# Transformer layer: decay-weighted attention and gated feed-forward over eight batches

A Trainium2 kernel in raw Bass, and a series of changes to it. Each change is traced through the code, then its result is given.

The kernel runs eleven phases, `p` from -2 to 8, of 32 slots each; one phase prepares batch `p + 1`, attends batch `p` and finishes batch `p - 1`. In every attention slot PE forms a pair of score tiles, DVE corrects the diagonal blocks, PE adds the negated row maxima, ACT takes the exponential, and in every second one PE accumulates the weighted values in `o_acc`. The phases' other matrix products, apart from the row scores in `rowscore`, go one at a time through the PSUM bank `work` as numbered jobs: PE raises `job_done`, the engine that empties the bank raises `job_read`, and PE starts a job only after the one before it has been read. ACT, DVE and Pool share the normalisations and the gating, and the sync engine loads `x`, spills the bfloat16 parts of q and k and loads them back as matmul operands. Counting semaphores alone order the engines, each wait naming the total for its phase and slot.

## The inputs

The reference program's inputs, by name, type and shape:

~~~text
L0_attn_x: float32 [8, 512, 128]
L0_attn_W_q: float32 [128, 128]
L0_attn_W_k: float32 [128, 128]
L0_attn_W_v: float32 [128, 128]
L0_attn_W_o: float32 [128, 128]
L0_attn_W_down_kv: float32 [128, 32]
L0_attn_W_up_k: float32 [32, 128]
L0_attn_W_up_v: float32 [32, 128]
L0_ffn_w_gate: int32 [384, 128]
L0_ffn_w_up: int32 [384, 128]
L0_ffn_w_down: int32 [128, 384]
~~~

## The kernel

This version passes the check below.

~~~python
from contextlib import ExitStack
import concourse.bass as bass
from concourse import mybir
F32 = mybir.dt.float32
BF16 = mybir.dt.bfloat16
I32 = mybir.dt.int32
ALU = mybir.AluOpType
ACT = mybir.ActivationFunctionType
B, S, D = 8, 512, 128
H, HD, DL = 16, 8, 32
HID = 384
P = 128
T = S // P
J = HID // P
HG = 4
NG = H // HG
SLOTS = 2 * T * NG
GS = SLOTS // NG
DECAY = 0.01
SCORE_SCALE = 1.0 / float(D) ** 0.5
DEQUANT = 1.0 / 127.0
EPS = 1e-5
Q_PART = (0, 0, 0, 1, 1, 2)
K_PART = (0, 1, 2, 0, 1, 0)
ROWS = HD * len(Q_PART)
MAX_ROW = 2 * ROWS
ALL_ROWS = MAX_ROW + 3
TWO_ONES = 0x3F803F80
QA, QB, KA, KB = range(4)
PRE = ((0, "xT", 0), (1, "q", 0), (3, "k", 0), (7, "v", 0), (27.5, "maxT", 4))
ATT = ((3.5, "maxT", 1), (11.5, "maxT", 2), (19.5, "maxT", 3), (10, "oT", 0), (18, "oT", 1), (26, "oT", 2))
POST = ((2, "oT", 3), (4, "aT", 0), (5, "y", 0), (12, "x1T", 0), (13, "gate", 0), (15, "gate", 1), (17, "up", 0),
        (19, "gate", 2), (21, "up", 1), (23, "up", 2),
        (24, "down", 0), (25, "down", 1), (27, "down", 2), (29, "down", 3))
LEAD = 12
MAX_TILES = 2
def started(n):
    return max(n, 0) if isinstance(n, int) else n
def runs(p):
    if not isinstance(p, int):
        return True, True, True
    return 0 <= p + 1 < B, 0 <= p < B, p >= 1
def normalises(p):
    return not isinstance(p, int) or p + 2 < B
def jobs(p):
    pre, att, post = runs(p)
    return sorted(((PRE if pre else ()) + (ATT if att else ()) + (POST if post else ())), key=lambda job: job[0])
def jobs_of(p, n):
    return [(kind, i) for slot, kind, i in jobs(p) if slot == n]
def job_number(p, kind, i=0):
    def whole(n):
        return min(n, B) if isinstance(n, int) else n
    before = len(PRE) * whole(p + 1) + len(ATT) * started(p) + len(POST) * started(p - 1)
    return before + [(k, m) for _, k, m in jobs(p)].index((kind, i)) + 1
def max_tiles(p, n):
    g, first = (n + LEAD) // GS, (n + LEAD) % GS * MAX_TILES
    pre, att, _ = runs(p)
    if not (pre if g >= NG else att):
        return g, ()
    return g, range(first, first + MAX_TILES)
def wait(eng, sem, n):
    if isinstance(n, int) and n <= 0:
        return
    eng.wait_ge(sem, n)
def sandwich(nc, x, w_q, w_k, w_v, w_o, w_dkv, w_uk, w_uv, w_gate, w_up, w_down, out):
    with ExitStack() as ctx:
        def sb(name, shape, dt=F32):
            return ctx.enter_context(nc.sbuf_tensor(name, shape, dt))
        def psum(name, shape):
            return ctx.enter_context(nc.psum_tensor(name, shape, F32))
        def sem(name):
            return ctx.enter_context(nc.semaphore(name))
        spill = nc.dram_tensor("qk_parts", (4, 3, P, S), BF16, kind="Internal").ap()
        score = psum("score", [P, 2, 2, S])
        rowscore = psum("rowscore", [P, 2, S])
        o_acc = psum("o_acc", [P, S])
        work = psum("work", [P, S])
        q_op = [sb(f"q_op{i}", [P, H, S], BF16) for i in range(2)]
        ka_op = [sb(f"ka_op{i}", [P, H, S], BF16) for i in range(2)]
        kb_op = [sb(f"kb_op{i}", [P, H, S], BF16) for i in range(2)]
        v_op = [sb(f"v_op{i}", [P, T, H, 32]) for i in range(2)]
        probs = sb("probs", [P, 4, 2, S])
        forms = sb("forms", [P, 4, S])
        parts = sb("parts", [P, 3, 4, S], BF16)
        qk = sb("qk", [P, 2, S])
        x_in = sb("x_in", [P, T, D])
        x_res = sb("x_res", [P, T, D])
        xn = sb("xn", [P, T, D])
        xn_t = sb("xn_t", [P, S])
        o_sb = sb("o_sb", [P, S])
        attn = sb("attn", [P, T, D])
        yn = sb("yn", [P, T, D])
        x1 = sb("x1", [P, T, D])
        x1n, x1n_t = x_res, xn_t
        gates = sb("gates", [P, 2, S])
        th = sb("th", [P, 2, S])
        attn_t = th[:, 0]
        hid = sb("hid", [P, J, S])
        row_max = sb("row_max", [P, 2, HG * T])
        max_junk = sb("max_junk", [P, 2, S], BF16)
        neg_max = sb("neg_max", [HG * T, 3, P], BF16)
        max_rest = sb("max_rest", [HG * T, P])
        den = sb("den", [P, T, HG])
        stats = [sb(f"stats{i}", [P, T, 6]) for i in range(4)]
        moments = [sb(f"moments{i}", [P, T, 2]) for i in range(4)]
        rstd = [sb(f"rstd{i}", [P, T]) for i in range(4)]
        mean_off = [sb(f"mean_off{i}", [P, T]) for i in range(4)]
        ident = sb("ident", [P, P])
        minus_half = sb("minus_half", [P, T])
        grow = sb("grow", [P, 3, S])
        fix_row = sb("fix_row", [P, S + (T - 1) * P])
        fix_key = sb("fix_key", [P, P])
        wq_sb = sb("wq_sb", [P, D])
        wq_raw = attn[:, 0, :]
        wo_sb = sb("wo_sb", [P, D])
        wkv = sb("wkv", [P, 2, D])
        wd_sb = sb("wd_sb", [P, DL])
        wup = sb("wup", [DL, 2, D])
        wkv_sum_t = sb("wkv_sum_t", [P, D])
        lat_t = sb("lat_t", [DL, D])
        wkv_full = sb("wkv_full", [P, 2, D])
        w_int = xn[:, 0:J, :].bitcast(I32), x1n[:, 0:J, :].bitcast(I32), yn[:, 0:J, :].bitcast(I32)
        w_raw = forms[:, 0:3, 0:HID]
        wffn = sb("wffn", [P, 3, J, P])
        x_tiles = x.rearrange("b (t p) d -> b p t d", p=P)
        out_tiles = out.rearrange("b (t p) d -> b p t d", p=P)
        x_loaded, xres_loaded, stored = sem("x_loaded"), sem("xres_loaded"), sem("stored")
        w_loaded, spilled, operands_in, max_in = sem("w_loaded"), sem("spilled"), sem("operands_in"), sem("max_in")
        const_ready, exp_ready, grow_ready = sem("const_ready"), sem("exp_ready"), sem("grow_ready")
        dequantised, sum_ready = sem("dequantised"), sem("sum_ready")
        fold_done, fold_copied = sem("fold_done"), sem("fold_copied")
        turned, turned_copied = sem("turned"), sem("turned_copied")
        op_ones, v_zeroed, v_set = sem("op_ones"), sem("v_zeroed"), sem("v_set")
        job_done, job_read = sem("job_done"), sem("job_read")
        form_ready, part1_ready, rest1_ready = sem("form_ready"), sem("part1_ready"), sem("rest1_ready")
        part2_ready, part3_ready = sem("part2_ready"), sem("part3_ready")
        root_ready = [sem(f"root_ready_{n}") for n in ("x", "y", "x1", "f")]
        scales_ready = [sem(f"scales_ready_{n}") for n in ("x", "y", "x1", "f")]
        normed = [sem(f"normed_{n}") for n in ("x", "y", "x1", "f")]
        tanh_ready, product_ready, silu_ready = sem("tanh_ready"), sem("product_ready"), sem("silu_ready")
        ln_step = [sem(f"ln_step_{n}") for n in ("x", "y", "x1", "f")]
        x1_ready = sem("x1_ready")
        out_ready = sem("out_ready")
        rowscore_ready, rowscore_used = sem("rowscore_ready"), sem("rowscore_used")
        neg1_ready, rest_ready, neg2_ready, neg3_ready = sem("neg1_ready"), sem("rest_ready"), sem("neg2_ready"), sem("neg3_ready")
        score_ready, fixed, shifted = sem("score_ready"), sem("fixed"), sem("shifted")
        exp_done, pv_done, o_copied = sem("exp_done"), sem("pv_done"), sem("o_copied")
        den_ready = sem("den_ready")
        passed = {e: sem(f"passed_{e}") for e in ("sp", "dve", "pool")}
        def wait_alone(eng, name, awaited, n):
            if isinstance(n, int):
                wait(eng, awaited, n)
            else:
                eng.wait_ge(awaited, n).then_inc(passed[name], 1)
        DMAS_IN = 4 * 3
        block = ctx.enter_context(nc.Block())
        def over_phases(phase):
            def engine(eng):
                for p in (-2, -1, 0, 1):
                    phase(eng, p, p % 2)
                with eng.Fori(0, (B - 4) // 2) as i:
                    phase(eng, i * 2 + 2, 0)
                    phase(eng, i * 2 + 3, 1)
                for p in (B - 2, B - 1, B):
                    phase(eng, p, p % 2)
            return engine
        def batch_of(dram, b):
            return dram[bass.ds(b, 1)].rearrange("a p t d -> p (a t) d")
        def sync_phase(sp, p, par):
            pre, att, post = runs(p)
            j = p + 1
            nxt = 1 - par
            def maxima_in(gg):
                op, g = (q_op[par] if gg < NG else q_op[nxt]), gg % NG
                wait_alone(sp, "sp", neg3_ready, NG * p + gg + 1)
                for c in range(3):
                    sp.dma_start(op[MAX_ROW + c:MAX_ROW + c + 1, g * HG:(g + 1) * HG, :]
                                 .rearrange("p h (q t) -> p (h q) t", q=T), neg_max[:, c, :]).then_inc(max_in, 16)
            if post:
                wait_alone(sp, "sp", job_done, job_number(p - 1, "x1T") if not isinstance(p, int) or p > 1 else 0)
                sp.dma_start(x_res[:], batch_of(x_tiles, p - 1)).then_inc(xres_loaded, 16)
            if normalises(p):
                wait_alone(sp, "sp", normed[0], 2 * (j + 1))
                sp.dma_start(x_in[:], batch_of(x_tiles, j + 1)).then_inc(x_loaded, 16)
            if pre:
                wait_alone(sp, "sp", operands_in, 16 * DMAS_IN * j)
            if att:
                maxima_in(1)
            if pre:
                for half in range(2):
                    wait_alone(sp, "sp", part3_ready, 2 * j + half + 1)
                    for form in (2 * half, 2 * half + 1):
                        sp.dma_start(spill[form].rearrange("c p t -> p c t"), parts[:, :, form, :]).then_inc(spilled, 16)
            if att:
                maxima_in(2)
            if pre:
                wait_alone(sp, "sp", shifted, SLOTS * (j - 1))
                wait_alone(sp, "sp", op_ones, 2)
                wait_alone(sp, "sp", spilled, 64 * (j + 1))
                for form in range(4):
                    op = (q_op, q_op, ka_op, kb_op)[form][nxt]
                    row = ROWS if form in (QB, KB) else 0
                    for n in (3, 2, 1):
                        if form in (KA, KB):
                            src = spill[form, 0:n].rearrange("c (d h) t -> (c d) (h t)", d=HD)
                        else:
                            src = spill[form, 3 - n:4 - n].rearrange("c (d h) t -> c d (h t)", d=HD) \
                                .broadcast_to([n, HD, H * S])
                        sp.dma_start(op[row:row + n * HD].rearrange("p h t -> p (h t)"), src).then_inc(operands_in, 16)
                        row += n * HD
            if att:
                maxima_in(3)
            if pre:
                maxima_in(4)
        @block.sync
        def _(sp):
            for dst, src in ((wkv[:, 0, :], w_k), (wkv[:, 1, :], w_v), (wd_sb[:], w_dkv), (wup[:, 0, :], w_uk),
                             (wup[:, 1, :], w_uv), (wq_raw, w_q), (wo_sb[:], w_o),
                             (w_int[0], w_gate.rearrange("(j p) d -> p j d", p=P)),
                             (w_int[1], w_up.rearrange("(j p) d -> p j d", p=P)),
                             (w_int[2], w_down.rearrange("d (j p) -> d j p", p=P))):
                sp.dma_start(dst, src).then_inc(w_loaded, 16)
            over_phases(sync_phase)(sp)
            sp.wait_ge(stored, 16 * B)
            sp.wait_ge(spilled, 16 * 4 * B)
        def pe_phase(pe, p, par):
            pre, att, post = runs(p)
            j, nxt = p + 1, 1 - par
            def scores(n):
                g, kt, pair = n // GS, n % GS // 2, n % 2
                if n == 0:
                    pe.wait_ge(operands_in, 16 * DMAS_IN * (p + 1))
                if n % GS == 0:
                    pe.wait_ge(max_in, 16 * 3 * (p * NG + g + 1))
                wait(pe, exp_done, SLOTS * p + n - 1)
                for i in range(2):
                    h = g * HG + 2 * pair + i
                    keys = slice(P * kt, P * kt + P)
                    bank = score[:, n % 2, i, :]
                    if kt < T - 1:
                        pe.matmul(bank[:, P * kt + P:S], ka_op[par][0:ALL_ROWS, h, keys],
                                  q_op[par][0:ALL_ROWS, h, P * kt + P:S], start=True, stop=True, skip_group_check=True)
                    if kt > 0:
                        pe.matmul(bank[:, 0:P * kt], kb_op[par][0:ALL_ROWS, h, keys],
                                  q_op[par][0:ALL_ROWS, h, 0:P * kt], start=True, stop=True, skip_group_check=True)
                    mm = pe.matmul(bank[:, keys], ka_op[par][0:MAX_ROW, h, keys], q_op[par][0:MAX_ROW, h, keys],
                                   start=True, stop=False, skip_group_check=True)
                mm.then_inc(score_ready, 1)
            def shift(n):
                g, kt, pair = n // GS, n % GS // 2, n % 2
                pe.wait_ge(fixed, SLOTS * p + n + 1)
                keys = slice(P * kt, P * kt + P)
                for i in range(2):
                    h = g * HG + 2 * pair + i
                    mm = pe.matmul(score[:, n % 2, i, keys], ka_op[par][MAX_ROW:ALL_ROWS, h, keys],
                                   q_op[par][MAX_ROW:ALL_ROWS, h, keys], start=False, stop=True, skip_group_check=True)
                mm.then_inc(shifted, 1)
            def row_scores(n):
                gg, tiles = max_tiles(p, n)
                side, g = (par if gg < NG else nxt), gg % NG
                for i in tiles:
                    if i == 0 and g == 0:
                        pe.wait_ge(operands_in, 16 * DMAS_IN * (j + 1))
                    wait(pe, rowscore_used, (NG * p + gg) * HG * T + i - 1)
                    h, qt = g * HG + i // T, i % T
                    pe.matmul(rowscore[:, i % 2, :], q_op[side][0:MAX_ROW, h, P * qt:P * qt + P],
                              ka_op[side][0:MAX_ROW, h, :], start=True, stop=True).then_inc(rowscore_ready, 1)
            def weighted(n):
                g, kt = n // GS, n % GS // 2
                pe.wait_ge(exp_done, SLOTS * p + n + 2)
                if kt == 0:
                    wait(pe, o_copied, NG * p + g)
                for i in range(HG):
                    mm = pe.matmul(o_acc[32 * i:32 * i + 32, :], v_op[par][:, kt, g * HG + i, :],
                                   probs[:, (n + i // 2) % 4, i % 2, :], start=kt == 0, stop=kt == T - 1)
                mm.then_inc(pv_done, 1)
            def weighted_last():
                if not post:
                    return
                pe.wait_ge(exp_done, SLOTS * p)
                for i in range(HG):
                    mm = pe.matmul(o_acc[32 * i:32 * i + 32, :], v_op[nxt][:, T - 1, H - HG + i, :],
                                   probs[:, (SLOTS - 2 + i // 2) % 4, i % 2, :], start=False, stop=True)
                mm.then_inc(pv_done, 1)
            def turn(src):
                for t in range(T):
                    mm = pe.transpose(work[:, P * t:P * t + P], src(t), ident[:])
                return mm
            def job(kind, i):
                wait(pe, job_read, job_number(p, kind, i) - 1)
                if kind == "xT":
                    pe.wait_ge(normed[0], 2 * (j + 1))
                    mm = turn(lambda t: xn[:, t, :])
                elif kind in "qk":
                    w = wq_sb[:] if kind == "q" else wkv_full[:, 0, :]
                    mm = pe.matmul(work[:], w, xn_t[:], start=True, stop=True)
                elif kind == "v":
                    for t in range(T):
                        mm = pe.matmul(work[:, P * t:P * t + P], xn_t[:, P * t:P * t + P], wkv_full[:, 1, :],
                                       start=True, stop=True)
                elif kind == "maxT":
                    pe.wait_ge(rowscore_used, HG * T * (NG * p + i + 1))
                    mm = pe.transpose(work[0:HG * T, 0:P], row_max[:, i % 2, :], ident[:])
                elif kind == "oT":
                    pe.wait_ge(o_copied, NG * (p - 1 if i == 3 else p) + i + 1)
                    mm = turn(lambda t: o_sb[:, P * t:P * t + P])
                elif kind == "aT":
                    mm = turn(lambda t: attn[:, t, :])
                elif kind == "y":
                    for t in range(T):
                        mm = pe.matmul(work[:, P * t:P * t + P], attn_t[:, P * t:P * t + P], wo_sb[:],
                                       start=True, stop=True)
                elif kind == "x1T":
                    pe.wait_ge(normed[2], 2 * p)
                    mm = turn(lambda t: x1n[:, t, :])
                elif kind in ("gate", "up"):
                    mm = pe.matmul(work[:], wffn[:, 0 if kind == "gate" else 1, i, :], x1n_t[:], start=True, stop=True)
                else:
                    for k in range(J):
                        mm = pe.matmul(work[:, 0:P], hid[:, k, P * i:P * i + P], wffn[:, 2, k, :],
                                       start=k == 0, stop=k == J - 1)
                mm.then_inc(job_done, 1)
            if att:
                scores(0)
            row_scores(0)
            for n in range(SLOTS):
                if att and n + 1 < SLOTS:
                    scores(n + 1)
                if att:
                    shift(n)
                for kind, i in jobs_of(p, n):
                    job(kind, i)
                if n == 0:
                    weighted_last()
                elif att and n % 2 == 0:
                    weighted(n - 2)
                if n + 1 < SLOTS:
                    row_scores(n + 1)
                for kind, i in jobs_of(p, n + .5):
                    job(kind, i)
        @block.tensor
        def _(pe):
            pe.wait_ge(const_ready, 1)
            pe.wait_ge(sum_ready, 1)
            pe.transpose(score[:, 0, 0, 0:D], wkv[:, 0, :], ident[:]).then_inc(fold_done, 1)
            pe.wait_ge(fold_copied, 1)
            pe.matmul(score[0:DL, 0, 1, 0:D], wd_sb[:], wkv_sum_t[:], start=True, stop=True).then_inc(fold_done, 1)
            pe.wait_ge(fold_copied, 2)
            for i in range(2):
                mm = pe.matmul(score[:, 0, 0, D * i:D * i + D], lat_t[:], wup[:, i, :], start=True, stop=True)
            mm.then_inc(fold_done, 1)
            for m in range(3):
                pe.wait_ge(dequantised, m + 1)
                for k in range(J):
                    mm = pe.transpose(score[:, 1, m % 2, P * k:P * k + P] if m < 2 else o_acc[:, P * k:P * k + P],
                                      w_raw[:, m, P * k:P * k + P], ident[:])
                mm.then_inc(turned, 1)
            pe.wait_ge(fold_copied, 3)
            pe.wait_ge(turned_copied, 3)
            over_phases(pe_phase)(pe)
        def act_phase(act, p, par):
            pre, att, post = runs(p)
            j, nxt = p + 1, 1 - par
            def norm_apply(src, dst, which, b, half):
                if half == 0:
                    act.wait_ge(scales_ready[which], b + 1)
                for t in (2 * half, 2 * half + 1):
                    ins = nc.scalar.activation(dst[:, t, :], src[:, t, :], ACT.Identity,
                                               scale=rstd[which][:, t:t + 1], bias=mean_off[which][:, t:t + 1])
                ins.then_inc(normed[which], 1)
            def first_part(half):
                f = slice(2 * half, 2 * half + 2)
                act.wait_ge(form_ready, 2 * j + half + 1)
                wait(act, spilled, 64 * j)
                nc.scalar.copy(parts[:, 0, f, :], forms[:, f, :]).then_inc(part1_ready, 1)
            def second_part(half):
                f = slice(2 * half, 2 * half + 2)
                act.wait_ge(rest1_ready, 2 * j + half + 1)
                nc.scalar.copy(parts[:, 1, f, :], forms[:, f, :]).then_inc(part2_ready, 1)
            for n in range(SLOTS):
                if att:
                    act.wait_ge(shifted, SLOTS * p + n + 1)
                    wait(act, pv_done, SLOTS // 2 * p + n // 2 - 1)
                    nc.scalar.activation(probs[:, n % 4], score[:, n % 2], ACT.Exp,
                                         scale=SCORE_SCALE).then_inc(exp_done, 1)
                if (post and n == 0) or (att and n and n % GS == 0):
                    act.wait_ge(pv_done, SLOTS // 2 * p + n // 2)
                    wait(act, job_done, job_number(p, "oT", n // GS - 2) if n > GS else job_number(p, "oT", 3) if n and post
                         else job_number(p - 1, "oT", 2) if post else 0)
                    nc.scalar.copy(o_sb[:], o_acc[:]).then_inc(o_copied, 1)
                for kind, i in jobs_of(p, n):
                    if kind in ("maxT", "oT", "up"):
                        continue
                    act.wait_ge(job_done, job_number(p, kind, i))
                    if kind == "xT":
                        nc.scalar.copy(xn_t[:], work[:]).then_inc(job_read, 1)
                    elif kind in ("q", "k"):
                        nc.scalar.copy(qk[:, 0 if kind == "q" else 1, :], work[:]).then_inc(job_read, 1)
                    elif kind == "v":
                        wait(act, pv_done, SLOTS // 2 * (j - 1))
                        act.wait_ge(v_set, 2)
                        nc.scalar.copy(v_op[nxt][:, :, :, 0:HD],
                                       work[:].rearrange("p (t h d) -> p t h d", t=T, h=H)).then_inc(job_read, 1)
                    elif kind == "aT":
                        nc.scalar.copy(attn_t, work[:]).then_inc(job_read, 1)
                    elif kind == "y":
                        wait(act, out_ready, p - 1)
                        nc.scalar.copy(yn[:].rearrange("p t d -> p (t d)"), work[:]).then_inc(job_read, 1)
                    elif kind == "x1T":
                        nc.scalar.copy(x1n_t[:], work[:]).then_inc(job_read, 1)
                    elif kind == "gate":
                        nc.scalar.copy(gates[:, i % 2], work[:]).then_inc(job_read, 1)
                        act.wait_ge(job_read, job_number(p, kind, i))
                        nc.scalar.activation(th[:, i % 2], gates[:, i % 2], ACT.Tanh, scale=0.5).then_inc(tanh_ready, 1)
                    elif kind == "down":
                        if i == 0:
                            act.wait_ge(x1_ready, p)
                        nc.scalar.copy(yn[:, i, :], work[:, 0:P]).then_inc(job_read, 1)
                if pre:
                    if n == 3:
                        first_part(0)
                    elif n == 5:
                        first_part(1)
                    elif n == 6:
                        second_part(0)
                    elif n == 9:
                        second_part(1)
                if normalises(p):
                    if n in (14, 16):
                        norm_apply(x_in, xn, 0, j + 1, (n - 14) // 2)
                if post:
                    if n in (7, 8):
                        norm_apply(yn, yn, 1, p - 1, n - 7)
                    elif n in (10, 11):
                        norm_apply(x1, x1n, 2, p - 1, n - 10)
                    elif n == 31:
                        norm_apply(yn, yn, 3, p - 1, 0)
                        norm_apply(yn, yn, 3, p - 1, 1)
        @block.scalar
        def _(act):
            act.wait_ge(exp_ready, 3)
            nc.scalar.activation(grow[:, 0, :], grow[:, 0, :], ACT.Exp, scale=-DECAY)
            nc.scalar.activation(grow[:, 2, :], grow[:, 2, :], ACT.Exp, scale=-DECAY)
            nc.scalar.activation(grow[:, 1, :], grow[:, 1, :], ACT.Exp, scale=DECAY)
            nc.scalar.activation(fix_row[:], fix_row[:], ACT.Exp, scale=2 * DECAY)
            nc.scalar.activation(fix_key[:], fix_key[:], ACT.Exp, scale=2 * DECAY).then_inc(grow_ready, 1)
            act.wait_ge(fold_done, 1)
            nc.scalar.copy(wkv_sum_t[:], score[:, 0, 0, 0:D]).then_inc(fold_copied, 1)
            act.wait_ge(fold_done, 2)
            nc.scalar.copy(lat_t[:], score[0:DL, 0, 1, 0:D]).then_inc(fold_copied, 1)
            act.wait_ge(w_loaded, 16 * 10)
            nc.scalar.copy(wq_sb[:].rearrange("p (d h) -> p h d", h=H), wq_raw.rearrange("p (h d) -> p h d", h=H))
            act.wait_ge(fold_done, 3)
            nc.scalar.copy(wkv_full[:, 0, :].rearrange("p (d h) -> p h d", h=H),
                           score[:, 0, 0, 0:D].rearrange("p (h d) -> p h d", h=H))
            nc.scalar.copy(wkv_full[:, 1, :], score[:, 0, 0, D:2 * D]).then_inc(fold_copied, 1)
            for m in range(3):
                act.wait_ge(turned, m + 1)
                src = score[:, 1, m, 0:HID] if m < 2 else o_acc[:, 0:HID]
                nc.scalar.copy(wffn[:, m], src.rearrange("p (j q) -> p j q", j=J)).then_inc(turned_copied, 1)
            over_phases(act_phase)(act)
        def dve_phase(dve, p, par):
            pre, att, post = runs(p)
            j = p + 1
            def norm_sums(src, which, tiles=range(T)):
                for t in tiles:
                    ins = nc.vector.bn_stats(stats[which][:, t, :], src[:, t, :])
                if t == T - 1:
                    ins.then_inc(ln_step[which], 1)
            def norm_moments(which, b):
                step, st, mo = ln_step[which], stats[which], moments[which]
                wait_alone(dve, "dve", step, 3 * b + 1)
                for t in range(T):
                    ins = nc.vector.bn_aggr(mo[:, t, :], st[:, t, :])
                ins.then_inc(step, 1)
                dve.wait_ge(step, 3 * b + 2)
                nc.vector.tensor_scalar(mean_off[which][:], mo[:, :, 0], -1.0, None, ALU.mult)
                nc.vector.tensor_scalar(rstd[which][:], mo[:, :, 1], EPS, None, ALU.add).then_inc(step, 1)
            def fix(n):
                kt = n % GS // 2
                dve.wait_ge(score_ready, SLOTS * p + n + 1)
                block_ = score[:, n % 2, :, P * kt:P * kt + P]
                nc.vector.tensor_tensor(block_, block_, fix_key[:, None, :].broadcast_to([P, 2, P]),
                                        ALU.mult).then_inc(fixed, 1)
            def maximum(n, half):
                gg, tiles = max_tiles(p, n)
                for i in tiles[half:half + 1]:
                    wait_alone(dve, "dve", rowscore_ready, (NG * p + gg) * HG * T + i + 1)
                    first = P * (T - 1 - i % T)
                    nc.vector.tensor_tensor_reduce(out=max_junk[:, i % 2, :], in0=rowscore[:, i % 2, :],
                                                   in1=fix_row[:, first:first + S], scale=1.0, scalar=-3.0e38,
                                                   op0=ALU.mult, op1=ALU.max,
                                                   accum_out=row_max[:, gg % 2, i:i + 1]).then_inc(rowscore_used, 1)
            def heads_out(g, done_groups):
                sums = work[:].rearrange("p (t i c) -> p t i c", t=T, i=HG)
                nc.vector.reciprocal(den[:], sums[:, :, :, HD]).then_inc(den_ready, 1)
                dve.wait_ge(den_ready, done_groups + 1)
                dst = attn[:, :, g * HG * HD:(g + 1) * HG * HD].rearrange("p t (i d) -> p t i d", i=HG)
                nc.vector.tensor_tensor(dst, sums[:, :, :, 0:HD], den[:, :, :, None].broadcast_to([P, T, HG, HD]),
                                        ALU.mult).then_inc(job_read, 1)
            def split_maxima(n):
                for kind, i in jobs_of(p, n - .5):
                    mg = NG * p + i
                    raw = work[0:HG * T, 0:P]
                    dve.wait_ge(job_done, job_number(p, kind, i))
                    wait(dve, max_in, 48 * mg)
                    nc.vector.tensor_scalar(neg_max[:, 0, :], raw, -1.0, None, ALU.mult).then_inc(neg1_ready, 1)
                    dve.wait_ge(neg1_ready, mg + 1)
                    nc.vector.scalar_tensor_tensor(out=max_rest[:], in0=raw, scalar=-1.0, in1=neg_max[:, 0, :],
                                                   op0=ALU.mult, op1=ALU.subtract).then_inc(job_read, 1)
            for n in range(SLOTS):
                if att:
                    fix(n)
                if jobs_of(p, n):
                    split_maxima(n)
                maximum(n, 0)
                if not jobs_of(p, n):
                    split_maxima(n)
                if post and n == 6:
                    dve.wait_ge(job_read, job_number(p, "y"))
                    norm_sums(yn, 1)
                if normalises(p) and n == 8:
                    dve.wait_ge(x_loaded, 16 * (j + 2))
                    norm_sums(x_in, 0)
                if post and n == 9:
                    dve.wait_ge(x1_ready, p)
                    norm_sums(x1, 2)
                if post and n > 0:
                    for kind, i in jobs_of(p, n - 1):
                        if kind == "down":
                            dve.wait_ge(job_read, job_number(p, "down", i))
                            norm_sums(yn, 3, (i,))
                maximum(n, 1)
                if normalises(p) and n == 8:
                    norm_moments(0, j + 1)
                if post and n in (6, 9, 30):
                    norm_moments({6: 1, 9: 2, 30: 3}[n], p - 1)
                for kind, i in jobs_of(p, n):
                    number = job_number(p, kind, i)
                    if kind == "oT":
                        dve.wait_ge(job_done, number)
                        heads_out(i, NG * (p - 1 if i == 3 else p) + i)
                    elif kind == "up":
                        dve.wait_ge(silu_ready, J * (p - 1) + i + 1)
                        dve.wait_ge(job_done, number)
                        nc.vector.tensor_tensor(hid[:, i, :], th[:, i % 2], work[:], ALU.mult).then_inc(job_read, 1)
        @block.vector
        def _(dve):
            dve.wait_ge(w_loaded, 16 * 10)
            nc.vector.tensor_tensor(wkv[:, 0, :], wkv[:, 0, :], wkv[:, 1, :], ALU.add).then_inc(sum_ready, 1)
            for m in range(3):
                nc.vector.tensor_scalar(w_raw[:, m, :].rearrange("p (j d) -> p j d", j=J), w_int[m], DEQUANT,
                                        0.5 if m == 2 else 1.0, ALU.mult, ALU.mult).then_inc(dequantised, 1)
            dve.wait_ge(const_ready, 3)
            nc.vector.tensor_scalar(fix_row[:], fix_row[:], 0.0, None, ALU.min).then_inc(exp_ready, 1)
            nc.vector.tensor_scalar(fix_key[:], fix_key[:], 0.0, None, ALU.min).then_inc(exp_ready, 1)
            for i in range(2):
                nc.vector.memset(ka_op[i][0:MAX_ROW].rearrange("p h t -> p (h t)").bitcast(F32), 0.0)
                nc.vector.memset(kb_op[i][0:MAX_ROW].rearrange("p h t -> p (h t)").bitcast(F32), 0.0)
                for op in (ka_op, kb_op):
                    ins = nc.vector.memset(op[i][MAX_ROW:ALL_ROWS].rearrange("p h t -> p (h t)").bitcast(I32), TWO_ONES)
                ins.then_inc(op_ones, 1)
            dve.wait_ge(grow_ready, 1)
            over_phases(dve_phase)(dve)
        def pool_phase(pool, p, par):
            pre, att, post = runs(p)
            j = p + 1
            def form(half):
                f = slice(2 * half, 2 * half + 2)
                pool.wait_ge(job_read, job_number(p, "k" if half else "q"))
                wait(pool, part3_ready, 2 * j)
                nc.gpsimd.tensor_tensor(forms[:, f, :], qk[:, half:half + 1, :].broadcast_to([P, 2, S]),
                                        grow[:, half and 1 or 0:(half and 1 or 0) + 2, :],
                                        ALU.mult).then_inc(form_ready, 1)
            def rest(half):
                f = slice(2 * half, 2 * half + 2)
                pool.wait_ge(part1_ready, 2 * j + half + 1)
                nc.gpsimd.tensor_tensor(forms[:, f, :], forms[:, f, :], parts[:, 0, f, :],
                                        ALU.subtract).then_inc(rest1_ready, 1)
            def third_part(half):
                f = slice(2 * half, 2 * half + 2)
                pool.wait_ge(part2_ready, 2 * j + half + 1)
                nc.gpsimd.tensor_tensor(parts[:, 2, f, :], forms[:, f, :], parts[:, 1, f, :],
                                        ALU.subtract).then_inc(part3_ready, 1)
            def inverse_root(which, b):
                pool.wait_ge(ln_step[which], 3 * b + 3)
                nc.gpsimd.tensor_tensor(rstd[which][:], rstd[which][:], minus_half[:], ALU.pow).then_inc(root_ready[which], 1)
                pool.wait_ge(root_ready[which], b + 1)
                nc.gpsimd.tensor_tensor(mean_off[which][:], mean_off[which][:], rstd[which][:],
                                        ALU.mult).then_inc(scales_ready[which], 1)
            for n in range(SLOTS):
                for kind, i in jobs_of(p, n - .5):
                    mg = NG * p + i
                    wait_alone(pool, "pool", job_read, job_number(p, kind, i))
                    nc.gpsimd.tensor_copy(neg_max[:, 1, :], max_rest[:]).then_inc(neg2_ready, 1)
                    pool.wait_ge(neg2_ready, mg + 1)
                    nc.gpsimd.tensor_tensor(neg_max[:, 2, :], max_rest[:], neg_max[:, 1, :],
                                            ALU.subtract).then_inc(neg3_ready, 1)
                for kind, i in jobs_of(p, n - 1):
                    if kind == "gate":
                        pool.wait_ge(tanh_ready, J * (p - 1) + i + 1)
                        nc.gpsimd.tensor_tensor(th[:, i % 2], th[:, i % 2], gates[:, i % 2], ALU.mult).then_inc(product_ready, 1)
                        pool.wait_ge(product_ready, J * (p - 1) + i + 1)
                        nc.gpsimd.tensor_tensor(th[:, i % 2], th[:, i % 2], gates[:, i % 2], ALU.add).then_inc(silu_ready, 1)
                if pre and n == 2:
                    form(0)
                if pre and n == 4:
                    form(1)
                if pre and n == 5:
                    rest(0)
                if post and n == 6:
                    inverse_root(1, p - 1)
                if pre and n == 7:
                    rest(1)
                if post and n == 8:
                    pool.wait_ge(xres_loaded, 16 * p)
                    pool.wait_ge(normed[1], 2 * p)
                    wait(pool, stored, 16 * (p - 1))
                    nc.gpsimd.tensor_tensor(x1[:], yn[:], x_res[:], ALU.add).then_inc(x1_ready, 1)
                if pre and n == 9:
                    third_part(0)
                if post and n == 9:
                    inverse_root(2, p - 1)
                if pre and n == 10:
                    third_part(1)
                if normalises(p) and n == 11:
                    inverse_root(0, j + 1)
                if post and n == 30:
                    inverse_root(3, p - 1)
                if post and n == 31:
                    pool.wait_ge(normed[3], 2 * p)
                    nc.gpsimd.tensor_tensor(x1[:], yn[:], x1[:], ALU.add).then_inc(out_ready, 1)
                    pool.wait_ge(out_ready, p)
                    pool.dma_start(batch_of(out_tiles, p - 1), x1[:]).then_inc(stored, 16)
        @block.gpsimd
        def _(pool):
            nc.gpsimd.memset(minus_half[:], -0.5)
            nc.gpsimd.memset(ident[:], 0.0).then_inc(v_zeroed, 1)
            pool.wait_ge(v_zeroed, 1)
            nc.gpsimd.affine_select(out=ident[:], in_=ident[:], compare_op=ALU.not_equal, fill=1.0, base=0,
                                    pattern=[[-1, P]], channel_multiplier=1).then_inc(const_ready, 1)
            nc.gpsimd.iota(fix_row[:], pattern=[[-1, S + (T - 1) * P]], base=(T - 1) * P, channel_multiplier=1,
                           allow_small_or_imprecise_dtypes=True).then_inc(const_ready, 1)
            nc.gpsimd.iota(fix_key[:], pattern=[[1, P]], base=0, channel_multiplier=-1,
                           allow_small_or_imprecise_dtypes=True).then_inc(const_ready, 1)
            nc.gpsimd.iota(grow[:], pattern=[[0, 3], [1, S]], base=-(S // 2), channel_multiplier=0,
                           allow_small_or_imprecise_dtypes=True).then_inc(exp_ready, 1)
            for i in range(2):
                nc.gpsimd.memset(v_op[i][:], 0.0).then_inc(v_zeroed, 1)
                pool.wait_ge(v_zeroed, i + 2)
                nc.gpsimd.memset(v_op[i][:, :, :, HD:HD + 1], 1.0).then_inc(v_set, 1)
            pool.wait_ge(grow_ready, 1)
            pool.wait_ge(turned, 3)
            over_phases(pool_phase)(pool)
INPUTS = ("L0_attn_x", "L0_attn_W_q", "L0_attn_W_k", "L0_attn_W_v", "L0_attn_W_o", "L0_attn_W_down_kv",
          "L0_attn_W_up_k", "L0_attn_W_up_v", "L0_ffn_w_gate", "L0_ffn_w_up", "L0_ffn_w_down")
def kernel(**inputs):
    import numpy as np
    import concourse.bacc as bacc
    from concourse.bass_utils import run_bass_kernel_spmd
    nc = bacc.Bacc("TRN2", target_bir_lowering=False, num_devices=1)
    arrays, args = {}, []
    for name in INPUTS:
        a = np.ascontiguousarray(inputs[name])
        arrays[name] = a
        args.append(nc.dram_tensor(name, a.shape, mybir.dt.from_np(a.dtype), kind="ExternalInput").ap())
    out = nc.dram_tensor("out", (B, S, D), F32, kind="ExternalOutput").ap()
    sandwich(nc, *args, out)
    result = run_bass_kernel_spmd(nc, [arrays], core_ids=[0])
    return result.results[0]["out"]
~~~

## The check

Each version is built for the chip and then run in the instruction-level simulator with its race detector on. The run must end, and the outputs must be finite and agree with the reference within bounds. A version can fail by a data race (a PSUM bank conflict among them), a semaphore race, a deadlock, NaN or inf, wrong values, a read of memory that it has not written, or a refusal by the build. The simulator fills memory that was never written with NaN and refuses most reads of bytes that still belong to an earlier tile.

## Change 1, to the kernel above

~~~diff
--- before.py
+++ after.py
@@ -429,8 +429,9 @@
                     if n in (14, 16):
                         norm_apply(x_in, xn, 0, j + 1, (n - 14) // 2)
                 if post:
-                    if n in (7, 8):
-                        norm_apply(yn, yn, 1, p - 1, n - 7)
+                    if n == 7:
+                        norm_apply(yn, yn, 1, p - 1, 0)
+                        norm_apply(yn, yn, 1, p - 1, 1)
                     elif n in (10, 11):
                         norm_apply(x1, x1n, 2, p - 1, n - 10)
                     elif n == 31:
~~~

The change makes ACT apply both halves of the `yn` normalisation in slot 7, where the second half was applied in slot 8. Two things are to be checked: whether the wait on `scales_ready[1]` made for half 0 also covers the reads of `rstd[1]` and `mean_off[1]` by half 1, and whether `normed[1]` reaches `2 * p` only once all four tiles of `yn` are normalised.

Pool's `inverse_root(1, p - 1)` writes `rstd[1]`, all four columns, raises `root_ready[1]`, waits for it, then writes all four columns of `mean_off[1]` with the batch's only increment of `scales_ready[1]`. ACT's wait for half 0 asks for `b + 1 = p`, so columns 0 to 3 of both are complete. Half 1 follows in ACT's queue. DVE next writes them in slot 6 of the next phase, behind the `job_read` of `y` that ACT raises in slot 5, after both halves. One wait covers all the reads.

Each `norm_apply` call puts one increment on its last activation: tile 1, then tile 3. In phase `p` the count is `2 * p - 1` after tile 1 and `2 * p` after tile 3. The Trainium skill (PSUM — Partial Sum Buffer) calls ACT's queue strict FIFO and says an attached increment fires on completion, so `pool.wait_ge(normed[1], 2 * p)` means four finished tiles. Half 1 carries no wait, so no new wait stands ahead of slot 8's exponential.

Verdict: it passes the check.

Result: the version passed the check.

## Change 2, to the kernel above

~~~diff
--- before.py
+++ after.py
@@ -28,8 +28,8 @@
 TWO_ONES = 0x3F803F80
 QA, QB, KA, KB = range(4)
 PRE = ((0, "xT", 0), (1, "q", 0), (3, "k", 0), (7, "v", 0), (27.5, "maxT", 4))
-ATT = ((3.5, "maxT", 1), (11.5, "maxT", 2), (19.5, "maxT", 3), (10, "oT", 0), (18, "oT", 1), (26, "oT", 2))
-POST = ((2, "oT", 3), (4, "aT", 0), (5, "y", 0), (12, "x1T", 0), (13, "gate", 0), (15, "gate", 1), (17, "up", 0),
+ATT = ((3.5, "maxT", 1), (11.5, "maxT", 2), (19.5, "maxT", 3), (9, "oT", 0), (18, "oT", 1), (26, "oT", 2))
+POST = ((2, "oT", 3), (4, "aT", 0), (5, "y", 0), (13, "x1T", 0), (14, "gate", 0), (15, "gate", 1), (17, "up", 0),
         (19, "gate", 2), (21, "up", 1), (23, "up", 2),
         (24, "down", 0), (25, "down", 1), (27, "down", 2), (29, "down", 3))
 LEAD = 12
@@ -431,8 +431,8 @@
                 if post:
                     if n in (7, 8):
                         norm_apply(yn, yn, 1, p - 1, n - 7)
-                    elif n in (10, 11):
-                        norm_apply(x1, x1n, 2, p - 1, n - 10)
+                    elif n in (11, 12):
+                        norm_apply(x1, x1n, 2, p - 1, n - 11)
                     elif n == 31:
                         norm_apply(yn, yn, 3, p - 1, 0)
                         norm_apply(yn, yn, 3, p - 1, 1)
@@ -522,7 +522,7 @@
                 if normalises(p) and n == 8:
                     dve.wait_ge(x_loaded, 16 * (j + 2))
                     norm_sums(x_in, 0)
-                if post and n == 9:
+                if post and n == 10:
                     dve.wait_ge(x1_ready, p)
                     norm_sums(x1, 2)
                 if post and n > 0:
@@ -533,8 +533,8 @@
                 maximum(n, 1)
                 if normalises(p) and n == 8:
                     norm_moments(0, j + 1)
-                if post and n in (6, 9, 30):
-                    norm_moments({6: 1, 9: 2, 30: 3}[n], p - 1)
+                if post and n in (6, 10, 30):
+                    norm_moments({6: 1, 10: 2, 30: 3}[n], p - 1)
                 for kind, i in jobs_of(p, n):
                     number = job_number(p, kind, i)
                     if kind == "oT":
~~~

The change moves `oT` 0 to slot 9, `x1T` and `gate` 0 one slot later, and the statistics and normalisation of `x1` one slot later. Two things are to be checked: whether `o_sb` holds group 0 when `oT` 0 reads it, and whether Pool's `inverse_root(2, p - 1)`, still in slot 9, can wait on `ln_step[2]` from slot 10 without a circular wait.

ACT copies `o_acc` into `o_sb` in slots 0, 8, 16 and 24, and its slot 8 copy brings `o_copied` to `4p + 1`, the count `oT` 0 awaits. That copy waits for `pv_done` of `16p + 4`, given by `weighted` 0, 2, 4 and 6 in PE slots 2 to 8, all ahead of PE's slot 9. The slot 16 copy waits for the `job_done` of `oT` 0. The job order `v`, `oT` 0, `maxT` 2, `x1T`, `gate` 0 is kept, so group 0 is in place. Slot 12 loses its job, so DVE runs `maximum(12, 0)` before `split_maxima(12)`; PE issues `row_scores(12)` ahead of `maxT` 2, so that order is free of a circle.

Pool's slot 9 wait asks `ln_step[2]` for `3p`, whose last increment DVE gives in slot 10. To get there DVE needs `x1_ready` from Pool slot 8, `oT` 0, which needs ACT slot 8, and `score_ready` for `fix(10)`, which needs the exponential of slot 8. ACT's `second_part(1)` needs Pool slot 7. None of these stands behind Pool's wait. ACT's slot 11 then waits on Pool's slot 9, and `x1T` in slot 13 on ACT's slot 12, so the chain runs one way.

Verdict: it passes the check.

Result: the version passed the check.

## Change 3, to the kernel above

~~~diff
--- before.py
+++ after.py
@@ -282,6 +282,13 @@
                     mm = pe.matmul(o_acc[32 * i:32 * i + 32, :], v_op[nxt][:, T - 1, H - HG + i, :],
                                    probs[:, (SLOTS - 2 + i // 2) % 4, i % 2, :], start=False, stop=True)
                 mm.then_inc(pv_done, 1)
+            def turn_weights():
+                for m in range(3):
+                    pe.wait_ge(dequantised, m + 1)
+                    for k in range(J):
+                        mm = pe.transpose(score[:, 1, m, P * k:P * k + P] if m < 2 else o_acc[:, P * k:P * k + P],
+                                          w_raw[:, m, P * k:P * k + P], ident[:])
+                    mm.then_inc(turned, 1)
             def turn(src):
                 for t in range(T):
                     mm = pe.transpose(work[:, P * t:P * t + P], src(t), ident[:])
@@ -320,6 +327,9 @@
                         mm = pe.matmul(work[:, 0:P], hid[:, k, P * i:P * i + P], wffn[:, 2, k, :],
                                        start=k == 0, stop=k == J - 1)
                 mm.then_inc(job_done, 1)
+            if isinstance(p, int) and p == 0:
+                pe.wait_ge(op_ones, 16 * 4)
+                pe.wait_ge(turned_copied, 3)
             if att:
                 scores(0)
             row_scores(0)
@@ -330,6 +340,8 @@
                     shift(n)
                 for kind, i in jobs_of(p, n):
                     job(kind, i)
+                if pre and not att and n == 8:
+                    turn_weights()
                 if n == 0:
                     weighted_last()
                 elif att and n % 2 == 0:
~~~

The change adds `turn_weights`, called by PE in slot 8 of phase -1, and makes PE wait on `op_ones` and `turned_copied` before phase 0; the opening transposes stay. Two things are to be checked: whether `op_ones` reaches the `16 * 4` that PE awaits, and whether `forms`, which `w_raw` views, still holds the weights and is not being written when `turn_weights` reads it.

DVE's opening loop `for i in range(2)` raises `op_ones` by 1 each time, so it stops at 2, while PE asks for 64. PE would park there for good, but that wait stands at the head of phase 0, after the whole of phase -1.

`w_raw` is `forms[:, 0:3, 0:HID]`. Pool enters its phases once `turned` is 3, which the opening transposes give, and in slot 2 of phase -1 `form(0)` writes `forms[:, 0:2, :]` after `job_read` reaches 2. In slot 8 `turn_weights` waits only for `dequantised` of 1, reached in DVE's opening. PE's newest wait before that is the `v` job's, `job_read` of 3, from ACT's copy of `k` in slot 3; ACT awaits `form_ready` only after that copy, in `first_part(0)`. With `att` false there are no `scores`, and `row_scores` starts at slot 20.

No wait that PE has made follows `form(0)`, so the read of `forms` for `m` = 0 is unordered against Pool's write. The region by then belongs to q products, and this is met before the `op_ones` wait.

Verdict: it fails with a data race.

Result: the version failed with a data race.

~~~text
RaceCondition: Single-core race (core 0)
READ(forms) without proper synchronization with prior op WRITE(forms) which is Pool instruction #18, but this READ is only synchronized with Pool instructions through #17.
Prior Instruction I-8486 :  PL TensorTensor wait:S[job_read]>=2 out=[dt.float32@forms_set:[[2048, 128], [1, 1024]]] in=[dt.float32@qk_set:[[1024, 128], [0, 2], [1, 512]], dt.float32@grow_set:[[1536, 128], [1, 1024]]] op=AluOpType.mult  update:S[form_ready]++1
Current Instruction I-455 :  PE Matmult wait:S[dequantised]>=1 out=[dt.float32@score_set+1024:[[2048, 128], [1, 128]]] in=[dt.float32@ident_set:[[128, 128], [1, 128]], dt.float32@forms_set:[[2048, 128], [1, 128]]] start_tensor_calc=True stop_tensor_calc=True is_transpose=True tile_size=(128, 128) tile_position=(0, 0) 
Prior Instruction Traceback:
  File
~~~

## Change 4, to the kernel above

~~~diff
--- before.py
+++ after.py
@@ -28,10 +28,10 @@
 TWO_ONES = 0x3F803F80
 QA, QB, KA, KB = range(4)
 PRE = ((0, "xT", 0), (1, "q", 0), (3, "k", 0), (7, "v", 0), (27.5, "maxT", 4))
-ATT = ((3.5, "maxT", 1), (11.5, "maxT", 2), (19.5, "maxT", 3), (10, "oT", 0), (18, "oT", 1), (26, "oT", 2))
+ATT = ((3.5, "maxT", 1), (11.5, "maxT", 2), (19.5, "maxT", 3), (9, "oT", 0), (18, "oT", 1), (26, "oT", 2))
 POST = ((2, "oT", 3), (4, "aT", 0), (5, "y", 0), (12, "x1T", 0), (13, "gate", 0), (15, "gate", 1), (17, "up", 0),
         (19, "gate", 2), (21, "up", 1), (23, "up", 2),
-        (24, "down", 0), (25, "down", 1), (27, "down", 2), (29, "down", 3))
+        (25, "down", 0), (27, "down", 1), (28, "down", 2), (29, "down", 3))
 LEAD = 12
 MAX_TILES = 2
 def started(n):
~~~

The change moves `oT` 0 from slot 10 to 9 and `down` 0, 1 and 2 to slots 25, 27 and 28. Two things are to be checked: whether `o_copied` guarantees group 0 in `o_sb` for `oT` 0 in slot 9, and whether `split_maxima` and `maximum` in slot 28 keep an order free of circular waits with `maxT` 4 now between `down` 1 and `down` 2.

`oT` 0 waits for `o_copied` of `4p + 1`. ACT reaches that count in slot 8, with a copy that itself waits for `pv_done` of `16p + 4`: `weighted` 0, 2, 4 and 6, the last issued in PE slot 8. ACT's slot 8 needs nothing from PE's slot 9, and `o_sb` is rewritten only in slot 16, after the `job_done` of `oT` 0. Group 0 is therefore there to read.

Slot 28 now holds `down` 2, so DVE runs `fix(28)`, `split_maxima(28)`, then `maximum(28, 0)`. `maxT` 4 needs the `job_read` of `down` 1, from ACT slot 27, and `rowscore_used` of `64p + 80`, complete after DVE slot 27. PE issues `row_scores(28)` ahead of `maxT` 4, needing only those same maxima. The `max_in` count of `48 * (4p + 4)` was already awaited by `scores(24)`. DVE's read of `maxT` 4 then releases `down` 2, and `row_scores(29)` comes after it. DVE sums `down` 0 to 3 in slots 26, 28, 29 and 30, the last ahead of `norm_moments` in slot 30. Every wait points to earlier work.

Verdict: it passes the check.

Result: the version passed the check.

## Change 5, to the kernel above

~~~diff
--- before.py
+++ after.py
@@ -289,7 +289,7 @@
             def job(kind, i):
                 wait(pe, job_read, job_number(p, kind, i) - 1)
                 if kind == "xT":
-                    pe.wait_ge(normed[0], 2 * (j + 1))
+                    pe.wait_ge(normed[0], j + 1)
                     mm = turn(lambda t: xn[:, t, :])
                 elif kind in "qk":
                     w = wq_sb[:] if kind == "q" else wkv_full[:, 0, :]
@@ -311,7 +311,7 @@
                         mm = pe.matmul(work[:, P * t:P * t + P], attn_t[:, P * t:P * t + P], wo_sb[:],
                                        start=True, stop=True)
                 elif kind == "x1T":
-                    pe.wait_ge(normed[2], 2 * p)
+                    pe.wait_ge(normed[2], p)
                     mm = turn(lambda t: x1n[:, t, :])
                 elif kind in ("gate", "up"):
                     mm = pe.matmul(work[:], wffn[:, 0 if kind == "gate" else 1, i, :], x1n_t[:], start=True, stop=True)
~~~

The change lowers PE's wait on `normed[0]` before `xT` to `j + 1` and its wait on `normed[2]` before `x1T` to `p`. Two things are to be checked: whether every tile of `xn` for the batch is written before the `xT` transposes read it, and whether both halves of `x1n` are written before the `x1T` transposes read them.

Each `norm_apply` call increments its semaphore once, on its second tile, so a batch adds 2 to `normed[0]`: one after tile 1, one after tile 3. Batch 0 is normalised in phase -2, tiles 0 and 1 in ACT's slot 14, tiles 2 and 3 in slot 16. PE has no job in phase -2. In phase -1 `j` is 0, the `job_read` wait for `xT` is 0 and is skipped, and the new wait asks for 1. That count is reached after tile 1. The third transpose reads `xn[:, 2, :]` with no wait for ACT's write of that tile in front of it: a data race at the first `xT`.

`x1T` has the same fault. In phase 1 `normed[2]` of 1 means only half 0 of batch 0, and PE's `exp_done` wait in `scores(13)` covers the exponential of slot 11, which ACT issues before half 1. From phase 2 on, a wait for `p` is met by earlier batches. The first `x1T` comes in phase 1, so the race on `xn` is met first.

Verdict: it fails with a data race.

Result: the version failed with a data race.

~~~text
RaceCondition: Single-core race (core 0)
READ(xn) without proper synchronization with prior op WRITE(xn) which is Activation instruction #16, but this READ is only synchronized with Activation instructions through #15.
Prior Instruction I-4683 : ACT Activation out=[dt.float32@xn_set+256:[[512, 128], [1, 128]]] in=[dt.float32@x_in_set+256:[[512, 128], [1, 128]], dt.float32@mean_off0_set+2:[[4, 128], [1, 1]], dt.float32@rstd0_set+2:[[4, 128], [1, 1]], 0] func=ActivationFunctionType.Identity 
Current Instruction I-443 :  PE Matmult out=[dt.float32@work_set+256:[[512, 128], [1, 128]]] in=[dt.float32@ident_set:[[128, 128], [1, 128]], dt.float32@xn_set+256:[[512, 128], [1, 128]]] start_tensor_calc=True stop_tensor_calc=True is_transpose=True tile_size=(128, 128) tile_position=(0, 0) 
~~~
